# A change to a kernel

A Trainium2 kernel in raw Bass. Each change is traced through the code before it is run; then its result is given, and at the end why.

## The inputs

From the reference program:

~~~python
kernel_name = 'mk_prb_d2_jaxref_r4_1a1d88'
~~~

The reference program's inputs, by name, type and shape:

~~~text
L0_attn_x: float32 [8, 512, 256]
L0_attn_Wq: float32 [256, 256]
L0_attn_Wk: float32 [256, 256]
L0_attn_Wv: float32 [256, 256]
L0_attn_Wg: float32 [256, 256]
L0_attn_Wgt: float32 [256, 16]
L0_attn_Wo: float32 [256, 256]
L0_ffn_gate_w: float32 [256, 8]
L0_ffn_w1: float32 [8, 256, 128]
L0_ffn_w2: float32 [8, 128, 256]
L0_ffn_w3: float32 [8, 256, 128]
L1_attn_W_in: float32 [1024, 256]
L1_attn_conv_w: float32 [512, 1, 4]
L1_attn_conv_b: float32 [512]
L1_attn_W_x: float32 [33, 512]
L1_attn_W_dt: float32 [512, 1]
L1_attn_b_dt: float32 [512]
L1_attn_A_log: float32 [512, 16]
L1_attn_D_param: float32 [512]
L1_attn_W_out: float32 [256, 512]
L1_ffn_gamma_light: float32 [256]
L1_ffn_wq_light: float32 [256, 512]
L1_ffn_wkv_light: float32 [256, 1024]
L1_ffn_wo_light: float32 [512, 256]
L1_ffn_q_routing_token: float32 [256]
L1_ffn_kv_routing_token: float32 [256]
L1_ffn_gamma_heavy: float32 [256]
L1_ffn_wq_heavy: float32 [256, 512]
L1_ffn_wkv_heavy: float32 [1024, 256]
L1_ffn_wo_heavy: float32 [512, 256]
~~~

## The kernel

This version passes the check below. Parts that the changes do not touch are left out, as marked.

~~~python
from contextlib import ExitStack
import numpy as np
import concourse.bass as bass
from concourse import mybir
from concourse.alu_op_type import AluOpType as ALU
F32 = mybir.dt.float32
ACT = mybir.ActivationFunctionType
X_AXIS = mybir.AxisListType.X
P = 128
B, T, D = 8, 512, 256
NT = T // P
ND = D // P
H, HD, CH = 16, 16, 64
HG = 4
E, HID = 8, 128
EG = 2
DI, DS, CONV = 512, 16, 4
NB = DI // P
AH, DH = 8, 64
HIDA = AH * DH
NA = HIDA // P
NQ = 256
# ... lines 23 to 26 left out
class Own:
    def __init__(self, eng, sem):
        self.eng, self.sem, self.n = eng, sem, 0
    def __call__(self, ins):
        ins.then_inc(self.sem, 1)
        self.n += 1
        return self.n
    def need(self, n):
        self.eng.wait_ge(self.sem, n)
    def now(self, ins):
        self.need(self(ins))
# ... lines 38 to 47 left out
def layer0(nc, x, w, scr, PB, const, load_ln_exp):
    ctx = ExitStack()
    with ctx:
        def sb(name, shape):
            return ctx.enter_context(nc.sbuf_tensor(name, [P, *shape], F32))
        Wqk, Wvg, Wsm = sb("Wqk", [ND, 2 * D]), sb("Wvg", [ND, 2 * D]), sb("Wsm", [ND, H + E])
        Wo, W1, W3 = sb("Wo", [ND, D]), sb("W1", [ND, E, HID]), sb("W3", [ND, E, HID])
# ... lines 55 to 58 left out
        tri, bdmask, before = sb("tri", [CH]), sb("bdmask", [CH]), sb("before", [E, E])
        half = sb("half", [P])
        XI = sb("XI", [NT, D])
        X, XN, XT = sb("X", [NT, D]), sb("XN", [NT, D]), sb("XT", [ND, T])
# ... lines 63 to 74 left out
        S, kvm, sdec = sb("S", [2 * NT, D]), sb("kvm", [2, D]), sb("sdec", [D])
# ... lines 76 to 78 left out
        S2 = sb("S2", [NT])
# ... lines 80 to 85 left out
        over = {n: ctx.enter_context(nc.semaphore("a_" + n)) for n in ("x_in", "x1_st", "xn2_st", "s_st")}
        with nc.Block() as block:
            @block.sync
            def _(sp):
                loads = [
                    (Wqk[:, :, 0:D], w["L0_attn_Wq"].rearrange("(k p) n -> p k n", p=P)),
                    (Wqk[:, :, D:2 * D], w["L0_attn_Wk"].rearrange("(k p) n -> p k n", p=P)),
                    (Wvg[:, :, 0:D], w["L0_attn_Wv"].rearrange("(k p) n -> p k n", p=P)),
                    (Wvg[:, :, D:2 * D], w["L0_attn_Wg"].rearrange("(k p) n -> p k n", p=P)),
                    (Wsm[:, :, 0:H], w["L0_attn_Wgt"].rearrange("(k p) n -> p k n", p=P)),
                    (Wsm[:, :, H:H + E], w["L0_ffn_gate_w"].rearrange("(k p) n -> p k n", p=P)),
                    (Wo[:], w["L0_attn_Wo"].rearrange("(k p) n -> p k n", p=P)),
                    (W2[:], w["L0_ffn_w2"].rearrange("e p n -> p e n")),
                    (tok[:], w["L1_ffn_q_routing_token"].rearrange("(o d) -> o d", o=1).broadcast_to([P, D])),
                ]
                for k in range(ND):
                    for dst, name in ((W1, "L0_ffn_w1"), (W3, "L0_ffn_w3")):
                        loads.append((dst[:, k], w[name][:, k * P:(k + 1) * P, :].rearrange("e p n -> p e n")))
                sp.dma_start(XI[:], x[0].rearrange("(t p) d -> p t d", p=P)).then_inc(over["x_in"], 16)
                for dst, src in loads:
                    sp.dma_start(dst, src).then_inc(s["w_in"], 16)
                sp.wait_ge(s["w_in"], 16 * len(loads))
            @block.gpsimd
            def _(pool):
                own = Own(pool, s["own_g"])
                for t, v in ((Qp, 0.0), (Kp, 0.0), (suffix, 1.0), (prefix, 1.0), (chunk0, 1.0),
# ... lines 112 to 117 stand in the diff
                own.now(pool.affine_select(out=suffix[:], in_=suffix[:], compare_op=ALU.is_gt, fill=0.0, base=0,
                                       pattern=[[-1, P]], channel_multiplier=1))
                own.now(pool.affine_select(out=prefix[:], in_=prefix[:], compare_op=ALU.is_ge, fill=0.0, base=0,
                                       pattern=[[1, P]], channel_multiplier=-1))
                for c in range(2):
                    own.now(pool.affine_select(out=tri[c * CH:(c + 1) * CH], in_=tri[c * CH:(c + 1) * CH],
                                           compare_op=ALU.is_ge, fill=0.0, base=0,
                                           pattern=[[1, CH]], channel_multiplier=-1))
                for r in range(4):
                    q = bdmask[32 * r:32 * r + 32]
                    own.now(pool.memset(q, 0.0))
                    own.now(pool.memset(q[:, HD * r:HD * (r + 1)], 1.0))
                own.now(pool.affine_select(out=before[:], in_=before[:], compare_op=ALU.is_gt, fill=0.0, base=0,
                                       pattern=[[1, E], [-1, E]], channel_multiplier=0))
                own.now(pool.memset(suffix[CH:P, 0:CH], 0.0))
                own.now(pool.memset(prefix[0:CH, CH:P], 0.0))
        clear(nc, s)
        ident = const["ident"]
        with nc.Fori(0, B) as b:
          with nc.Block() as block:
            @block.sync
            def _(sp):
                def rows_of(name, t):
                    return scr[name][bass.ds(b, 1), t * P:(t + 1) * P, :].rearrange("o p d -> p (o d)")
                for t in range(NT):
                    if t == NT - 1:
                        sp.wait_ge(s["y_v"], EG * t + 1)
                        sp.dma_start(XI[:], x[bass.ds((b + 1) % B, 1), :, :].rearrange("o (t p) d -> p (o t) d", p=P)) \
                          .then_inc(over["x_in"], 16)
                    sp.wait_ge(s["x1_v"], t + 1)
                    sp.dma_start(rows_of("x1", t), X[:, t]).then_inc(over["x1_st"], 16)
                    sp.wait_ge(s["xn2_v"], t + 1)
                    sp.dma_start(rows_of("xn2", t), XN[:, t]).then_inc(over["xn2_st"], 16)
                sp.wait_ge(s["s_v"], NT)
                sp.dma_start(scr["s"][bass.ds(b, 1), :, :].rearrange("o p t -> p (o t)"), S2[:]) \
                  .then_inc(over["s_st"], 16)
            @block.gpsimd
            def _(pool):
                def power(out, base, after, value):
                    pool.wait_ge(s[after], value)
                    pool.tensor_tensor(out, base, half[:, 0:base.shape[1]], ALU.pow).then_inc(s["pow_g"], 1)
                def gates(t):
                    if t >= 2:
                        pool.wait_ge(s["arg_ps"], 2 * (t - 1))
                    pool.tensor_tensor(gU[:, t % 2], bc(gt[:, t], CH), mid(tri[:], H), ALU.mult) \
                        .then_inc(s["gU_g"], 1)
                def mask_decay(t):
                    pool.wait_ge(s["dec_raw"], 2 * (t + 1))
                    pool.tensor_tensor(dec[:, t], dec[:, t], mid(tri[:], H), ALU.mult).then_inc(s["dec_g"], 1)
                power(rstd[:], ve[:], "var", 1)
                pool.wait_ge(s["gt_v"], 1)
                gates(0)
                gates(1)
                gates(2)
                mask_decay(0)
                gates(3)
                power(rfac[:].rearrange("p t c -> p (t c)"), ssq[:].rearrange("p t c -> p (t c)"), "ssq_v", 1)
                for t in range(1, NT):
                    mask_decay(t)
                for t in range(NT):
                    power(hr[:, t], hs[:, t], "hs_v", t + 1)
                    power(rstd[:, t:t + 1], ve[:, t:t + 1], "var", t + 2)
            @block.tensor
            def _(pe):
                def mm(out, lhsT, rhs, start=True, stop=True):
                    return pe.matmul(out, lhsT, rhs, start=start, stop=stop)
# ... lines 184 to 247 left out
                def outer(t):
# ... lines 249 to 255 left out
                    for c in range(2 if t < NT - 1 else 1):
                        rows = slice(c * CH, (c + 1) * CH)
# ... lines 258 to 288 left out
                for t in range(NT):
# ... lines 290 to 293 left out
                    for c in range(2):
                        rows = slice(c * CH, (c + 1) * CH)
# ... lines 296 to 298 left out
                    for c in range(2):
                        rows, n = slice(c * CH, (c + 1) * CH), 2 * t + c
# ... lines 301 to 324 left out
            def _(act):
# ... lines 326 to 341 left out
                for t in range(NT):
# ... lines 343 to 345 left out
                    for i, dst in enumerate((Qp, Kp)):
                        src = PB[2 + t % 2][:, i * D:(i + 1) * D]
# ... lines 348 to 379 left out
                for t in range(NT):
# ... lines 381 to 387 left out
                    act.activation(OGT[:, :, t * P:(t + 1) * P], PB[0][:, 0:D].rearrange("p (k i) -> p k i", k=ND),
                                   ACT.Copy).then_inc(s["ogT_sb"], 1)
            @block.vector
            def _(dve):
                own = Own(dve, s["own_v"])
                def layernorm_stats(X, t0, t1):
                    for t in range(t0, t1):
                        own(dve.bn_stats(st[:, t], X[:, t]))
                    own.need(own.n)
                    for t in range(t0, t1):
                        own(dve.bn_aggr(mv[:, t], st[:, t]))
                    own.need(own.n)
                    dve.tensor_scalar(ve[:, t0:t1], mv[:, t0:t1, 1], LN_EPS, None, ALU.add).then_inc(s["var"], 1)
                def normalise(X, t):
                    return dve.tensor_scalar(XN[:, t], X[:, t], mv[:, t, 0:1], rstd[:, t:t + 1],
                                             ALU.subtract, ALU.mult)
# ... lines 404 to 410 stand in the diff
                dve.tensor_copy(XT[:, 1], PB[1][:]).then_inc(s["xT_sb"], 1)
                dve.wait_ge(s["sm_ps"], 1)
                dve.tensor_copy(SM[:].rearrange("p t h -> p (t h)"), PB[6][:, 0:NT * (H + E)]).then_inc(s["sm_tm"], 1)
                dve.wait_ge(s["sm_tm"], 1)
                dve.wait_ge(s["glog_a"], 1)
                own.now(dve.tensor_scalar(la[:], SM[:, :, 0:H], 0.0, None, ALU.min))
                own.now(dve.tensor_tensor(le[:], la[:], ll[:], ALU.subtract))
                dve.tensor_scalar(gt[:], le[:], 1.0 / 16.0, None, ALU.mult).then_inc(s["gt_v"], 1)
                own.now(dve.tensor_reduce(gm[:], SM[:, :, H:H + E], X_AXIS, ALU.max))
# ... lines 420 to 488 left out
                def hidden(n):
# ... lines 490 to 493 left out
                    for e in range(4):
                        q = dve.scalar_tensor_tensor(out=HH[:, n % 2, e], in0=PB[3][:, e * HID:(e + 1) * HID],
                                                     scalar=SC[:, t, 4 * g + e:4 * g + e + 1], in1=HS[:, n % 2, e],
                                                     op0=ALU.mult, op1=ALU.mult)
                    q.then_inc(s["h_v"], 1)
                def add_experts(n):
                    t = n // EG
# ... lines 501 to 514 stand in the diff
                dve.wait_ge(s["sc_v"], 1)
                decayed(0)
                state(0)
                for t in range(NT):
                    hidden(EG * t)
# ... lines 520 to 523 left out
                    own.now(dve.tensor_tensor(o, PB[0][:, D:2 * D].rearrange("p (h e) -> p h e", h=H),
                                              bc(ER[:, 1, t], HD), ALU.mult))
                    own.now(dve.tensor_tensor(O[:, t], O[:, t], PB[0][:, 0:D], ALU.add))
                    dve.tensor_scalar(O[:, t], O[:, t], fq[:, t:t + 1], None, ALU.mult).then_inc(s["o_v"], 1)
# ... lines 528 to 535 left out
                    dve.tensor_tensor(O[:, t], O[:, t], SG[:, t], ALU.mult).then_inc(s["og_v"], 1)
# ... lines 537 to 542 left out
                    dve.tensor_tensor(X[:, t], X[:, t], PB[0][:, D:2 * D], ALU.add).then_inc(s["x1_v"], 1)
                    if t < NT - 1:
                        state(t + 1)
                    dve.wait_ge(s["x1_v"], t + 1)
                    layernorm_stats(X, t, t + 1)
                next_input(NT - 1)
          clear(nc, s)
        with nc.Block() as block:
# ... lines 551 to 560 stand in the diff
        s0, es, mins, part = sb("s0", [B, NT]), sb("es", [B, NT]), sb("mins", [B, NT]), sb("part", [B])
        first, kinv, keys = sb("first", [B]), sb("kinv", [P]), sb("keys", [B, NT])
        rows = sb("rows", [P])
        s = {n: ctx.enter_context(nc.semaphore("r_" + n)) for n in
             "s_in const_g es_a mins_v part_v r_ps keys_v rows_ps rows_v stored".split()}
        with nc.Block() as block:
# ... lines 567 to 587 stand in the diff
                for i in range(1, ROUTE_ITERS):
                    pe.wait_ge(s["part_v"], i)
                    pe.matmul(PB[i % 2][:, 0:B], kinv[:], part[:], start=True, stop=True).then_inc(s["r_ps"], 1)
                pe.wait_ge(s["keys_v"], 1)
                pe.transpose(PB[2][0:B * NT, 0:P], keys[:].rearrange("p b t -> p (b t)"), const["ident"][:]) \
# ... lines 593 to 598 stand in the diff
                    if i > 1:
                        dve.wait_ge(s["r_ps"], i - 1)
                    r = first[:] if i == 1 else PB[(i - 1) % 2][:, 0:B]
                    if i == ROUTE_ITERS:
                        dve.tensor_tensor(keys[:], es[:], bc(r, NT), ALU.min).then_inc(s["keys_v"], 1)
                        break
                    dve.tensor_tensor(mins[:], es[:], bc(r, NT), ALU.min).then_inc(s["mins_v"], 1)
                    dve.wait_ge(s["mins_v"], i)
                    dve.tensor_reduce(part[:], mins[:], X_AXIS, ALU.add).then_inc(s["part_v"], 1)
                dve.wait_ge(s["rows_ps"], 1)
                dve.tensor_copy(rows[0:B * NT], PB[2][0:B * NT, 0:P]).then_inc(s["rows_v"], 1)
# ... lines 610 to 613 left out
def layer1(nc, out, w, scr, PB, const, load_ln_exp):
    SLOTS = 3
    NSC = DS * 2
    NQT = NQ // P
# ... lines 618 to 636 left out
    with ExitStack() as ctx:
        def sb(name, shape):
            return ctx.enter_context(nc.sbuf_tensor(name, [P, *shape], F32))
        Win, Wx, Wout = sb("Win", [ND, 2 * DI]), sb("Wx", [NB, 2 * DS + 1]), sb("Wout", [NB, D])
        cw, cb, Wdt, bdt, Dp = sb("cw", [NB, CONV]), sb("cb", [NB]), sb("Wdt", [NB]), sb("bdt", [NB]), sb("Dp", [NB])
        A = sb("A", [NB, DS])
        Wq, Wk, Wv = ([sb(f"W{n}{i}", [ND, HIDA]) for i in range(2)] for n in "qkv")
        Wo = [sb(f"Wao{i}", [NA, D]) for i in range(2)]
        gamma = sb("gamma", [2, ND])
        before = sb("before1", [T + 3 * P])
        half = sb("half1", [NT])
        X = sb("X1", [NT, D])
        XT, XRT = sb("XT1", [ND, T]), sb("XRT", [ND, T])
        XR = sb("XR", [NT, D])
        O, OT = XR[:, 0:2].rearrange("p t d -> p (t d)"), XR[:, 2:4].rearrange("p t d -> p (t d)")
        U, SZ, DEL, DU = (sb(n, [NB, T]) for n in ("U", "SZ", "DEL", "DU"))
# ... lines 653 to 660 left out
        Wxdt = sb("Wxdt", [NB, P])
        DA, HB2, HC = sb("DA", [2, 2, T]), sb("HB", [2, 2, T]), sb("HC", [3, 2, T])
        HB = [HB2[:, 0], HB2[:, 1], XT[:]]
        KR, KC = sb("KR", [T]), sb("KC", [NT])
        ahead, ties = sb("ahead", [NT]), sb("ties", [NT])
        numbers, SelT = sb("numbers", [NQ]), sb("SelT", [NQT, T])
        XG = KR[:].rearrange("p (k q) -> p k q", k=ND)
        ssq, fx = sb("ssq1", [NT]), sb("fx", [NT])
        Q = [sb("Qa0", [4, T]), sb("Qa1", [4, NQ])]
        K, V = ([sb(f"{n}{i}", [4, T]) for i in range(2)] for n in ("Ka", "Va"))
        XN = V[0][:, 0:2].rearrange("p a (c d) -> p (a c) d", d=D)
        act_junk, KJ = sb("act_junk", [2, D]), HC[:, 0]
# ... lines 673 to 754 stand in the diff
                sp.dma_start(scr["ssm"][:], SSM[0:2 * DS + 1]).then_inc(s["ssm_st"], 16)
                sp.wait_ge(s["ssm_st"], 16)
                for st in range(DS):
                    if st >= SLOTS:
                        sp.wait_ge(s["dbu_g"], 2 * (st - SLOTS + 1))
                        sp.wait_ge(s["hc_v"], 2 * (st - SLOTS + 1))
                    sp.dma_start(BC[:, st % SLOTS], scr["ssm"][1 + st:2 * DS + 1:DS, :].unsqueeze(0)
                                 .broadcast_to([P, 2, T])).then_inc(s[f"bc_in{st % SLOTS}"], 16)
                following = bass.ds((b + 1) % B, 1)
                sp.wait_ge(s["av_ps"], 2 * NT)
                sp.dma_start(XN, scr["xn2"][following, :, :].rearrange("o (t p) d -> p (o t) d", p=P)) \
                  .then_inc(over["xn_in"], 16)
                sp.wait_ge(s["pj_ps"], len(proj))
                sp.dma_start(KC[:], scr["key"][following, :, :].rearrange("o p t -> p (o t)")) \
                  .then_inc(over["key_in"], 16)
                sp.dma_start(KR[:], scr["keyrow"][following, :].broadcast_to([P, T])).then_inc(over["key_in"], 16)
                for t in range(NT):
                    sp.wait_ge(s["x_v"], t + 1)
                    sp.dma_start(out[bass.ds(b, 1), t * P:(t + 1) * P, :].rearrange("o p d -> p (o d)"), X[:, t]) \
                      .then_inc(over["out_st"], 16)
# ... lines 775 to 784 left out
            @block.gpsimd
            def _(pool):
                pool.memset(XP[:, :, 0:CONV - 1], 0.0).then_inc(s["pad_g"], 1)
                pool.wait_ge(s["ssq_v"], 1)
                pool.tensor_tensor(fx[:], ssq[:], half[:], ALU.pow).then_inc(s["pow_g"], 1)
                pool.wait_ge(s["rank_v"], 1)
                for t in range(NT):
                    pool.tensor_scalar(Sel[:, t], numbers[:], ahead[:, t:t + 1], None, ALU.is_equal) \
                        .then_inc(s["sel_g"], 1)
                for n in range(NSC + 2):
                    if n < NSC:
                        st, g = divmod(n, 2)
                        bc_loaded(pool, st)
                        if n < 2:
                            pool.wait_ge(s["du_v"], 2 * n + 2)
                        if n >= 3:
                            pool.wait_ge(s["hc_v"], n - 2)
                        pool.tensor_tensor(HB[n % 3], DU[:, 2 * g:2 * g + 2], mid(BC[:, st % SLOTS, 0], 2),
                                           ALU.mult).then_inc(s["dbu_g"], 1)
                    if n == 2:
                        pool.wait_ge(s["skip_v"], NB)
                    if n >= 2 and not added_by_dve(n - 2):
                        add_state(pool, n - 2, "add_g")
            @block.tensor
            def _(pe):
                def mm(out, lhsT, rhs, start=True, stop=True):
                    return pe.matmul(out, lhsT, rhs, start=start, stop=stop)
                pe.wait_ge(over["xn_in"], 16 * (b + 1))
                for t in range(NT):
                    for k in range(ND):
# ... lines 815 to 821 stand in the diff
                            for k in range(ND):
# ... lines 823 to 833 stand in the diff
                q.then_inc(s["ssm_ps"], 1)
# ... lines 835 to 845 stand in the diff
                        if what == "v":
                            q = mm(PB[2 + i % 4][:], XRT[:, k, j * P:(j + 1) * P], Wv[kind][:, k], k == 0, k == ND - 1)
                        elif what == "q" and kind:
                            if j == 0:
                                pe.wait_ge(s["gather_a"], 1)
                            q = mm(PB[2 + i % 4][:, 0:NQ], Wq[1][:, k, j * P:(j + 1) * P], XG[:, k], k == 0, k == ND - 1)
                        else:
                            W = (Wq if what == "q" else Wk)[kind]
                            q = mm(PB[2 + i % 4][:], W[:, k, j * P:(j + 1) * P], XRT[:, k], k == 0, k == ND - 1)
# ... lines 855 to 860 stand in the diff
                            mm(PB[1][:, k * NQ:(k + 1) * NQ], XR[:, t, k * P:(k + 1) * P], Sel[:, t],
                               t == 0, t == NT - 1)
                    for j in range(NQT):
                        for t in range(NT):
                            q = pe.transpose(PB[6 + j][:, t * P:(t + 1) * P], Sel[:, t, j * P:(j + 1) * P], ident[:])
                    q.then_inc(s["gather_ps"], 1)
                def attend(q):
                    m = q
                    if m < ITEMS:
                        par, bank = m % 2, PB[3 + m % 3]
                        rows = slice(DH * par, DH * (par + 1))
# ... lines 872 to 957 left out
            def _(act):
                own = Own(act, s["own_a"])
                def project(i):
                    kind, what, j = projections[i]
                    act.wait_ge(s["pj_ps"], i + 1)
                    dst = {"q": Q, "k": K, "v": V}[what][kind]
                    act.activation(dst[:, j], PB[2 + i % 4][:, 0:dst.shape[2]], ACT.Copy,
                                   scale=DH ** -0.5 if what == "q" else 1.0) \
                        .then_inc(s["pj_a"], 1)
                act.wait_ge(over["xn_in"], 16 * (b + 1))
                for t in range(NT):
                    if t >= 2:
                        act.wait_ge(s["ssq_a"], t - 1)
                    act.activation(act_junk[:, t % 2], XN[:, t], ACT.Square, accum_out=ssq[:, t:t + 1]) \
                        .then_inc(s["ssq_a"], 1)
                act.wait_ge(s["xT_ps"], 1)
                act.activation(XT[:, 0], PB[0][:], ACT.Copy).then_inc(s["xT_sb"], 1)
                for k in range(NB):
                    act.wait_ge(s["in_ps"], k + 1)
                    act.activation(XP[:, k, CONV - 1:], PB[4 + k][:], ACT.Copy)
                    act.activation(DEL[:, k], PB[4 + k][:], ACT.Identity, bias=cb[:, k:k + 1],
                                   scale=cw[:, k, CONV - 1:CONV]).then_inc(s["in_a"], 1)
                act.wait_ge(s["xrT_ps"], 1)
                for k in range(ND):
                    act.activation(XRT[:, k], PB[2 + k][:], ACT.Copy).then_inc(s["xrT_sb"], 1)
# ... lines 983 to 992 stand in the diff
                for g in range(NB // 2):
                    act.wait_ge(s["z_v"], 2 * g + 2)
                    e = DEL[:, 2 * g:2 * g + 2]
# ... lines 996 to 1001 stand in the diff
                        act.wait_ge(s["del_v"], 2 * n + 2)
                    if n >= 2:
                        act.wait_ge(s["scan_v"], n - 1)
                    for j in range(2):
                        q = act.activation(DA[:, n % 2, j, 1:], DEL[:, 2 * g + j, 1:], ACT.Exp,
                                           scale=A[:, 2 * g + j, st:st + 1])
                    q.then_inc(s["dA_a"], 1)
                def attend(q):
# ... lines 1010 to 1026 left out
                    if 0 <= m < ITEMS:
# ... lines 1028 to 1030 left out
                        act.activation(PT[:, m % 2], PB[6 + m % 2][:], ACT.Copy).then_inc(s["pt_a"], 1)
                    if last_of_tile(q - 5):
                        act.wait_ge(s["ot_ps"], tile_of(q - 5) + 1)
                        act.activation(OT, PB[0][:], ACT.Copy).then_inc(s["ot_a"], 1)
                for what, i in plan:
                    if what == "proj":
                        project(i)
                    elif what == "gather":
                        act.wait_ge(s["gather_ps"], 1)
                        act.activation(XG, PB[1][:].rearrange("p (k q) -> p k q", k=ND), ACT.Copy) \
                           .then_inc(s["gather_a"], 1)
                        act.activation(SelT[:, 0], PB[6][:], ACT.Copy).then_inc(s["gather_a"], 1)
                    elif what == "att":
# ... lines 1044 to 1049 stand in the diff
                dve.wait_ge(s["xT_ps"], 1)
                dve.tensor_copy(XT[:, 1], PB[1][:]).then_inc(s["xT_sb"], 1)
                dve.wait_ge(s["ssq_a"], NT)
                dve.tensor_scalar(ssq[:], ssq[:], 1e-24, None, ALU.max).then_inc(s["ssq_v"], 1)
                dve.wait_ge(s["pow_g"], 1)
                dve.wait_ge(over["x_in"], 16 * (b + 1))
                dve.wait_ge(over["xn_in"], 16 * (b + 1))
                for t in range(NT):
                    dve.tensor_scalar(XR[:, t], XN[:, t], fx[:, t:t + 1], D ** 0.5, ALU.mult, ALU.mult) \
                        .then_inc(s["xr_v"], 1)
                dve.wait_ge(s["pad_g"], 1)
                for k in range(NB):
                    dve.wait_ge(s["in_a"], k + 1)
# ... lines 1063 to 1078 left out
                dve.tensor_tensor(ahead[:], ahead[:], ties[:], ALU.add).then_inc(s["rank_v"], 1)
                dve.wait_ge(s["dt_ps"], 1)
                for k in range(NB):
                    dve.tensor_scalar(DU[:, k], PB[0][:], Wdt[:, k:k + 1], bdt[:, k:k + 1], ALU.mult, ALU.add) \
                        .then_inc(s["z_v"], 1)
                for g in range(NB // 2):
                    dve.wait_ge(s["soft_a"], g + 1)
                    pair = slice(2 * g, 2 * g + 2)
                    dve.scalar_tensor_tensor(out=DEL[:, pair], in0=DU[:, pair], scalar=0.0, in1=DEL[:, pair],
                                             op0=ALU.max, op1=ALU.add).then_inc(s["del_v"], 2)
                    dve.wait_ge(s["del_v"], 2 * g + 2)
                    dve.tensor_tensor(DU[:, pair], DEL[:, pair], U[:, pair], ALU.mult).then_inc(s["du_v"], 2)
                dve.wait_ge(s["du_v"], NB)
                for k in range(NB):
                    dve.tensor_scalar(YA[:, k], U[:, k], Dp[:, k:k + 1], None, ALU.mult).then_inc(s["skip_v"], 1)
                dve.wait_ge(s["skip_v"], NB)
# ... lines 1095 to 1100 stand in the diff
                    dve.wait_ge(s["dA_a"], n + 1)
                    dve.wait_ge(s["dbu_g"], n + 1)
                    h = HB[n % 3].rearrange("p j t -> p (j t)")
                    dve.tensor_tensor_scan(h, DA[:, n % 2].rearrange("p j t -> p (j t)"), h, 0.0,
                                           ALU.mult, ALU.add).then_inc(s["scan_v"], 1)
# ... lines 1106 to 1146 left out
                for what, i in plan:
                    if what == "gather":
                        dve.wait_ge(s["gather_ps"], 1)
                        dve.tensor_copy(SelT[:, 1], PB[7][:]).then_inc(s["gather_v"], 1)
                    elif what == "att":
                        attend(i)
                    elif what == "scan":
                        if i < NSC:
                            scan(i)
                        if 0 <= i - 1 < NSC:
                            times_c(i - 1)
                        if 0 <= i - 2 < NSC and added_by_dve(i - 2):
                            add_state(dve, i - 2, "add_v")
                        if i == NSC + 1:
                            gate()
                for t in range(NT):
                    dve.wait_ge(s["y_ps"], t + 1)
                    dve.tensor_tensor(X[:, t], X[:, t], PB[OUT_BANKS[t]][:, 0:D], ALU.add).then_inc(s["x_v"], 1)
          clear(nc, s)
        with nc.Block() as block:
# ... lines 1167 to 1174 stand in the diff
        "x1": nc.dram_tensor("x1_scratch", [B, T, D], F32).ap(),
        "xn2": nc.dram_tensor("xn2_scratch", [B, T, D], F32).ap(),
        "s": nc.dram_tensor("s_scratch", [B, P, NT], F32).ap(),
        "key": nc.dram_tensor("key_scratch", [B, P, NT], F32).ap(),
        "keyrow": nc.dram_tensor("keyrow_scratch", [B, T], F32).ap(),
        "ssm": nc.dram_tensor("ssm_scratch", [2 * DS + 1, T], F32).ap(),
    }
    def load_ln_exp(act):
        act.add_instruction(mybir.InstLoadActFuncSet(name=nc.get_next_instruction_name(), act_func_set_id=LN_EXP_TABLE,
                                                     ins=[], outs=[]))
    with ExitStack() as ctx:
        PB = [ctx.enter_context(nc.psum_tensor(f"bank{i}", [P, 512], F32)) for i in range(8)]
        ident = ctx.enter_context(nc.sbuf_tensor("ident", [P, P], F32))
        made = ctx.enter_context(nc.semaphore("ident_made"))
        with nc.Block() as block:
            @block.gpsimd
            def _(pool):
                pool.memset(ident[:], 0.0).then_inc(made, 1)
                pool.wait_ge(made, 1)
                pool.affine_select(out=ident[:], in_=ident[:], compare_op=ALU.not_equal, fill=1.0, base=0,
                                   pattern=[[-1, P]], channel_multiplier=1).then_inc(made, 1)
                pool.wait_ge(made, 2)
        const = {"ident": ident}
# ... lines 1198 to 1223 left out
~~~

## The check

Each version is built for the chip and then run in the instruction-level simulator with its race detector on. The run must end, and the outputs must be finite and agree with the reference within bounds. A version can fail by a data race, a semaphore race, a deadlock, NaN or inf, wrong values, a read of memory that it has not written, or a refusal by the build. The simulator fills memory that was never written with NaN and refuses most reads of bytes that still belong to an earlier tile.

## Change 1, to the kernel above

~~~diff
--- before.py
+++ after.py
@@ -112,6 +112,9 @@
                              (chunk1, 0.0), (tri, 1.0), (bdmask, 1.0), (before, 1.0), (half, -0.5)):
                     own(pool.memset(t[:], v))
                 own(pool.memset(S[:, 0], 0.0))
+                for i, n in enumerate(("x1_st", "xn2_st", "s_st")):
+                    pool.memset(S2[:, i:i + 1], 0.0).then_inc(over[n], 1)
+                    pool.wait_ge(over[n], 1)
                 own.need(own.n)
                 own.now(pool.memset(chunk0[CH:P], 0.0))
                 own.now(pool.memset(chunk1[CH:P], 1.0))
@@ -404,7 +407,7 @@
                 dve.wait_ge(over["x_in"], 16 * (b + 1))
                 layernorm_stats(XI, 0, NT)
                 dve.wait_ge(s["pow_g"], 1)
-                dve.wait_ge(over["xn2_st"], 16 * NT * b)
+                dve.wait_ge(over["xn2_st"], 16 * NT * b + 1)
                 for t in range(NT):
                     normalise(XI, t).then_inc(s["xn_tm"], 1)
                 dve.wait_ge(s["xT_ps"], 1)
@@ -501,14 +504,14 @@
                     if n % EG:
                         dve.wait_ge(s["y_v"], n)
                     elif n == 0:
-                        dve.wait_ge(over["x1_st"], 16 * NT * b)
+                        dve.wait_ge(over["x1_st"], 16 * NT * b + 1)
                     dve.wait_ge(s["y_ps"], n + 1)
                     dve.tensor_tensor(X[:, t], (X if n % EG else XI)[:, t], PB[1][:, 0:D], ALU.add).then_inc(s["y_v"], 1)
                 def next_input(t):
                     dve.wait_ge(s["pow_g"], 4 + 2 * t)
                     normalise(X, t).then_inc(s["xn2_v"], 1)
                     if t == 0:
-                        dve.wait_ge(over["s_st"], 16 * b)
+                        dve.wait_ge(over["s_st"], 16 * b + 1)
                     dve.wait_ge(s["xn2_v"], t + 1)
                     dve.tensor_tensor_reduce(prod[:, t], XN[:, t], tok[:], 1.0, 0.0, ALU.mult, ALU.add,
                                              S2[:, t:t + 1]).then_inc(s["s_v"], 1)
@@ -551,10 +554,10 @@
             @block.sync
             def _(sp):
                 sp.wait_ge(over["x_in"], 16 * (B + 1))
-                sp.wait_ge(over["x1_st"], 16 * NT * B)
-                sp.wait_ge(over["xn2_st"], 16 * NT * B)
-                sp.wait_ge(over["s_st"], 16 * B)
-def routing(nc, scr, PB, const, load_weights):
+                sp.wait_ge(over["x1_st"], 16 * NT * B + 1)
+                sp.wait_ge(over["xn2_st"], 16 * NT * B + 1)
+                sp.wait_ge(over["s_st"], 16 * B + 1)
+def routing(nc, scr, PB, const, beside):
     with ExitStack() as ctx:
         def sb(name, shape):
             return ctx.enter_context(nc.sbuf_tensor(name, [P, *shape], F32))
@@ -567,21 +570,24 @@
             @block.sync
             def _(sp):
                 sp.dma_start(s0[:], scr["s"][:].rearrange("b p t -> p b t")).then_inc(s["s_in"], 16)
-                load_weights(sp)
+                beside["sync"](sp)
                 sp.wait_ge(s["keys_v"], 1)
                 sp.dma_start(scr["key"][:].rearrange("b p t -> p b t"), keys[:]).then_inc(s["stored"], 16)
                 sp.wait_ge(s["rows_v"], 1)
                 sp.dma_start(scr["keyrow"][:].rearrange("b (t p) -> (b t) p", p=P), rows[0:B * NT]) \
                   .then_inc(s["stored"], 16)
                 sp.wait_ge(s["stored"], 32)
+                beside["keys"](sp)
             @block.gpsimd
             def _(pool):
                 pool.memset(first[:], T / K_FETCH).then_inc(s["const_g"], 1)
                 pool.memset(kinv[:], 1.0 / K_FETCH).then_inc(s["const_g"], 1)
+                beside["gpsimd"](pool)
             @block.scalar
             def _(act):
                 act.wait_ge(s["s_in"], 16)
                 act.activation(es[:], s0[:], ACT.Exp).then_inc(s["es_a"], 1)
+                beside["scalar"](act)
             @block.tensor
             def _(pe):
                 pe.wait_ge(s["const_g"], 2)
@@ -593,6 +599,7 @@
                   .then_inc(s["rows_ps"], 1)
             @block.vector
             def _(dve):
+                beside["vector"](dve)
                 dve.wait_ge(s["es_a"], 1)
                 dve.wait_ge(s["const_g"], 2)
                 for i in range(1, ROUTE_ITERS + 1):
@@ -673,82 +680,86 @@
         YR = act_junk
         nmax, sums, rec = sb("nmax", [3, 4]), sb("sums", [TILES, AH]), sb("rec", [TILES, AH])
         names = """own_v own_a own_g xT_ps xT_sb ssq_a ssq_v pow_g xr_v xrT_ps xrT_sb
-            in_ps in_a conv_v u_a ssm_ps ssm_a ssm_st dt_ps z_v abs_a pad_g soft_a del_v du_v rank_v sel_g gather_ps gather_a gather_v
+            in_ps in_a sz_a conv_v u_a ssm_ps ssm_a ssm_st dt_ps z_v abs_a pad_g soft_a del_v du_v rank_v sel_g gather_ps gather_a gather_v
             bc_in0 bc_in1 bc_in2 dA_a dbu_g scan_v hc_v skip_v add_v add_g
             pj_ps pj_a s_ps max_v exp_a pt_ps pt_a av_ps on_v ot_ps ot_a yo_ps yo_v ym_v y_ps x_v"""
         s = {n: ctx.enter_context(nc.semaphore("b_" + n)) for n in names.split()}
-        over = {n: ctx.enter_context(nc.semaphore("b_" + n)) for n in ("w_in", "x_in", "xn_in", "key_in", "out_st")}
+        over = {n: ctx.enter_context(nc.semaphore("b_" + n)) for n in ("small_in", "w_in", "late_in", "x_in", "xn_in",
+                                                                       "key_in", "out_st")}
         def load_weights(sp):
             rows = "(k p) n -> p k n"
-            loads = [
-                (Win[:], w["L1_attn_W_in"].rearrange(rows, p=P)),
+            small = [
+                (A[:], w["L1_attn_A_log"].rearrange(rows, p=P)),
+                (gamma[:, 0], w["L1_ffn_gamma_light"]),
+                (gamma[:, 1], w["L1_ffn_gamma_heavy"]),
                 (Wx[:], w["L1_attn_W_x"].rearrange(rows, p=P)),
-                (Wout[:], w["L1_attn_W_out"].rearrange(rows, p=P)),
                 (cw[:], w["L1_attn_conv_w"].rearrange("(k p) o n -> p k (o n)", p=P)),
                 (cb[:], w["L1_attn_conv_b"]),
                 (Wdt[:], w["L1_attn_W_dt"]),
                 (bdt[:], w["L1_attn_b_dt"]),
                 (Dp[:], w["L1_attn_D_param"]),
-                (A[:], w["L1_attn_A_log"].rearrange(rows, p=P)),
+            ]
+            projected = [
                 (Wq[0][:], w["L1_ffn_wq_light"].rearrange(rows, p=P)),
                 (Wk[0][:], w["L1_ffn_wkv_light"][:, 0:HIDA].rearrange(rows, p=P)),
                 (Wv[0][:], w["L1_ffn_wkv_light"][:, HIDA:].rearrange(rows, p=P)),
-                (Wo[0][:], w["L1_ffn_wo_light"].rearrange(rows, p=P)),
                 (Wq[1][:], w["L1_ffn_wq_heavy"].rearrange(rows, p=P)),
-                (Wo[1][:], w["L1_ffn_wo_heavy"].rearrange(rows, p=P)),
-                (gamma[:, 0], w["L1_ffn_gamma_light"]),
-                (gamma[:, 1], w["L1_ffn_gamma_heavy"]),
             ]
             for k in range(ND):
                 kv = w["L1_ffn_wkv_heavy"][k * P:(k + 1) * P].rearrange("p (h c d) -> p h c d", c=2, d=DH)
                 for c, dst in enumerate((Wk[1], Wv[1])):
-                    loads.append((dst[:, k].rearrange("p (h d) -> p h d", d=DH), kv[:, :, c]))
-            for dst, src in loads:
-                sp.dma_start(dst, src).then_inc(over["w_in"], 16)
-            loaded.append(16 * len(loads))
-        loaded = []
-        routing(nc, scr, PB, const, load_weights)
-        with nc.Block() as block:
-            @block.sync
-            def _(sp):
-                sp.dma_start(XN, scr["xn2"][0].rearrange("(t p) d -> p t d", p=P)).then_inc(over["xn_in"], 16)
-                sp.dma_start(KC[:], scr["key"][0]).then_inc(over["key_in"], 16)
-                sp.dma_start(KR[:], scr["keyrow"][0:1, :].broadcast_to([P, T])).then_inc(over["key_in"], 16)
-                sp.wait_ge(over["w_in"], loaded[0])
-            @block.gpsimd
-            def _(pool):
-                own = Own(pool, s["own_g"])
-                own(pool.memset(half[:], -0.5))
-                own(pool.memset(DA[:], 0.0))
-                own.now(pool.memset(before[:], 1.0))
-                own.now(pool.affine_select(out=before[:], in_=before[:], compare_op=ALU.is_gt, fill=0.0,
-                                           base=3 * P, pattern=[[-1, T + 3 * P]], channel_multiplier=1))
-            @block.scalar
-            def _(act):
-                act.wait_ge(over["w_in"], loaded[0])
-                act.activation(A[:], A[:], ACT.Exp).then_inc(s["own_a"], 1)
-            @block.vector
-            def _(dve):
-                own = Own(dve, s["own_v"])
-                dve.wait_ge(over["w_in"], loaded[0])
-                dve.wait_ge(s["own_a"], 1)
-                own(dve.tensor_scalar(A[:], A[:], -1.0, None, ALU.mult))
-                own.now(dve.memset(numbers[:], 1.0))
-                own.now(dve.tensor_tensor_scan(numbers[:], numbers[:], numbers[:], -1.0, ALU.mult, ALU.add))
-                for k in range(NB):
-                    own(dve.tensor_copy(Wxdt[:, k], Wx[:, k, 0:1].broadcast_to([P, P])))
-                for i in range(2):
-                    for W in (Wq[i], Wk[i], Wv[i]):
-                        for k in range(ND):
-                            own(dve.tensor_scalar(W[:, k], W[:, k], gamma[:, i, k:k + 1], None, ALU.mult))
-                own.need(own.n)
+                    projected.append((dst[:, k].rearrange("p (h d) -> p h d", d=DH), kv[:, :, c]))
+            late = [
+                (Win[:], w["L1_attn_W_in"].rearrange(rows, p=P)),
+                (Wout[:], w["L1_attn_W_out"].rearrange(rows, p=P)),
+                (Wo[0][:], w["L1_ffn_wo_light"].rearrange(rows, p=P)),
+                (Wo[1][:], w["L1_ffn_wo_heavy"].rearrange(rows, p=P)),
+            ]
+            for loads, sem in ((small, "small_in"), (projected, "w_in"), (late, "late_in")):
+                for dst, src in loads:
+                    sp.dma_start(dst, src).then_inc(over[sem], 16)
+                loaded[sem] = 16 * len(loads)
+            sp.dma_start(XN, scr["xn2"][0].rearrange("(t p) d -> p t d", p=P)).then_inc(over["xn_in"], 16)
+        def load_keys(sp):
+            sp.dma_start(KC[:], scr["key"][0]).then_inc(over["key_in"], 16)
+            sp.dma_start(KR[:], scr["keyrow"][0:1, :].broadcast_to([P, T])).then_inc(over["key_in"], 16)
+            sp.wait_ge(over["late_in"], loaded["late_in"])
+        def set_constants(pool):
+            own = Own(pool, s["own_g"])
+            own(pool.memset(half[:], -0.5))
+            pool.memset(X[:, 0, 0:1], 0.0).then_inc(over["out_st"], 1)
+            pool.wait_ge(over["out_st"], 1)
+            own(pool.memset(DA[:], 0.0))
+            own.now(pool.memset(before[:], 1.0))
+            own.now(pool.affine_select(out=before[:], in_=before[:], compare_op=ALU.is_gt, fill=0.0,
+                                       base=3 * P, pattern=[[-1, T + 3 * P]], channel_multiplier=1))
+        def scale_weights(act):
+            own = Own(act, s["own_a"])
+            act.wait_ge(over["small_in"], loaded["small_in"])
+            own.now(act.activation(A[:], A[:], ACT.Exp))
+            own(act.activation(A[:], A[:], ACT.Copy, scale=-1.0))
+            for k in range(NB):
+                own(act.activation(Wxdt[:, k], Wx[:, k, 0:1].broadcast_to([P, P]), ACT.Copy))
+            act.wait_ge(over["w_in"], loaded["w_in"])
+            for i in range(2):
+                for W in (Wq[i], Wk[i], Wv[i]):
+                    for k in range(ND):
+                        own(act.activation(W[:, k], W[:, k], ACT.Copy, scale=gamma[:, i, k:k + 1]))
+            own.need(own.n)
+        def number(dve):
+            own = Own(dve, s["own_v"])
+            own.now(dve.memset(numbers[:], 1.0))
+            own.now(dve.tensor_tensor_scan(numbers[:], numbers[:], numbers[:], -1.0, ALU.mult, ALU.add))
+        loaded = {}
+        routing(nc, scr, PB, const, {"sync": load_weights, "keys": load_keys, "gpsimd": set_constants,
+                                     "scalar": scale_weights, "vector": number})
         clear(nc, s)
         ident = const["ident"]
         with nc.Fori(0, B) as b:
           with nc.Block() as block:
             @block.sync
             def _(sp):
-                sp.wait_ge(over["out_st"], 16 * NT * b)
+                sp.wait_ge(over["out_st"], 16 * NT * b + 1)
                 sp.dma_start(X[:], scr["x1"][bass.ds(b, 1), :, :].rearrange("o (t p) d -> p (o t) d", p=P)) \
                   .then_inc(over["x_in"], 16)
                 sp.wait_ge(s["ssm_a"], 1)
@@ -815,7 +826,13 @@
                         q = pe.transpose(PB[k][:, t * P:(t + 1) * P], XN[:, t, k * P:(k + 1) * P], ident[:])
                 q.then_inc(s["xT_ps"], 1)
                 pe.wait_ge(s["xT_sb"], 2)
-                for n in range(2 * NB):
+                def scan_in(n):
+                    if n >= NB:
+                        pe.wait_ge(s["in_a"], n - 3)
+                    for k in range(ND):
+                        q = mm(PB[4 + n % 4][:], Win[:, k, n * P:(n + 1) * P], XT[:, k], k == 0, k == ND - 1)
+                    q.then_inc(s["in_ps"], 1)
+                for n in range(NB + 2):
                     if n == NB:
                         for t in range(NT):
                             pe.wait_ge(s["xr_v"], t + 1)
@@ -823,11 +840,7 @@
                                 q = pe.transpose(PB[2 + k][:, t * P:(t + 1) * P], XR[:, t, k * P:(k + 1) * P],
                                                  ident[:])
                         q.then_inc(s["xrT_ps"], 1)
-                    if n >= NB:
-                        pe.wait_ge(s["in_a"], n - 3)
-                    for k in range(ND):
-                        q = mm(PB[4 + n % 4][:], Win[:, k, n * P:(n + 1) * P], XT[:, k], k == 0, k == ND - 1)
-                    q.then_inc(s["in_ps"], 1)
+                    scan_in(n)
                 for k in range(NB):
                     pe.wait_ge(s["u_a"], k + 1)
                     q = mm(PB[1][0:2 * DS + 1], Wx[:, k], U[:, k], k == 0, k == NB - 1)
@@ -835,11 +848,13 @@
                 for k in range(NB):
                     q = mm(PB[0][:], Wxdt[:, k], U[:, k], k == 0, k == NB - 1)
                 q.then_inc(s["dt_ps"], 1)
+                scan_in(NB + 2)
+                scan_in(NB + 3)
                 pe.wait_ge(s["xrT_sb"], 2)
                 def project(i):
                     kind, what, j = projections[i]
                     if i < 4:
-                        pe.wait_ge(s["in_a"], 2 * NB)
+                        pe.wait_ge(s["in_a"], NB + max(i - 1, 0))
                     else:
                         pe.wait_ge(s["pj_a"], i - 3)
                     for k in range(ND):
@@ -855,6 +870,7 @@
                     q.then_inc(s["pj_ps"], 1)
                 def gather():
                     pe.wait_ge(s["ssm_a"], 1)
+                    pe.wait_ge(s["in_a"], 2 * NB)
                     pe.wait_ge(s["sel_g"], NT)
                     for k in range(ND):
                         for t in range(NT):
@@ -983,10 +999,12 @@
                 for k in range(NB):
                     act.wait_ge(s["conv_v"], k + 1)
                     act.activation(U[:, k], DEL[:, k], ACT.Silu).then_inc(s["u_a"], 1)
-                for k in range(NB):
+                load_ln_exp(act)
+                def gate_in(k):
                     act.wait_ge(s["in_ps"], NB + k + 1)
-                    act.activation(SZ[:, k], PB[4 + k][:], ACT.Silu).then_inc(s["in_a"], 1)
-                load_ln_exp(act)
+                    act.activation(SZ[:, k], PB[4 + k][:], ACT.Copy).then_inc(s["in_a"], 1)
+                gate_in(0)
+                gate_in(1)
                 act.wait_ge(s["ssm_ps"], 1)
                 act.activation(SSM[0:2 * DS + 1], PB[1][0:2 * DS + 1], ACT.Copy).then_inc(s["ssm_a"], 1)
                 act.wait_ge(s["u_a"], NB)
@@ -996,6 +1014,7 @@
                     own.now(act.activation(e, DU[:, 2 * g:2 * g + 2], ACT.Abs))
                     own.now(act.activation(e, e, ACT.Exp, scale=-1.0))
                     act.activation(e, e, ACT.Ln, bias=1.0).then_inc(s["soft_a"], 1)
+                    gate_in(2 + g)
                 def decay(n):
                     st, g = divmod(n, 2)
                     if n < 2:
@@ -1044,6 +1063,10 @@
                         attend(i)
                     elif i < NSC:
                         decay(i)
+                        if i == NSC - 1:
+                            act.wait_ge(s["in_a"], 2 * NB)
+                            act.activation(SZ[:], SZ[:], ACT.Silu).then_inc(s["sz_a"], 1)
+                            load_ln_exp(act)
             @block.vector
             def _(dve):
                 own = Own(dve, s["own_v"])
@@ -1095,6 +1118,7 @@
                 def gate():
                     dve.wait_ge(s["add_v"], adds(NSC, True))
                     dve.wait_ge(s["add_g"], adds(NSC, False))
+                    dve.wait_ge(s["sz_a"], 1)
                     for k in range(NB):
                         dve.tensor_tensor(DU[:, k], YA[:, k], SZ[:, k], ALU.mult).then_inc(s["ym_v"], 1)
                 def scan(n):
@@ -1167,8 +1191,9 @@
             @block.sync
             def _(sp):
                 sp.wait_ge(over["xn_in"], 16 * (B + 1))
+                sp.wait_ge(over["x_in"], 16 * B)
                 sp.wait_ge(over["key_in"], 32 * (B + 1))
-                sp.wait_ge(over["out_st"], 16 * NT * B)
+                sp.wait_ge(over["out_st"], 16 * NT * B + 1)
 def build(nc, out, w):
     x = w["L0_attn_x"]
     scr = {
~~~

### Trace

**1. Hunks in order.**
- Layer 0 set-up: pool memsets S2 columns 0..2, each adding 1 to `x1_st`, `xn2_st`, `s_st`.
- Layer 0 loop and tail: waits on those three gain `+ 1`.
- `routing`: takes `beside` and runs five callbacks inside its block.
- Layer 1 set-up: new semaphores `sz_a`, `small_in`, `late_in`. Loads split in three, scaling moves from DVE to ACT, XN loads inside routing, `out_st` is seeded with 1.
- PE: `scan_in`; trips 6 and 7 move behind the `dt_ps` matmuls. `project` waits less on `in_a`; `gather` waits `in_a` 8.
- ACT: SZ is copied raw by `gate_in`. Silu on SZ comes at the last decay, with `sz_a`; `gate()` on DVE waits it.
- Tail: waits on `x_in` and `out_st`.

**2. Seeded semaphores.** Can a DMA wait be met early? `x1_st` is 1 after set-up, and pool waits for it before the block ends. At b = 0 the wait is 1. At b = 1 it is 65, which needs all four stores of 16. At the end it is 16·4·8 + 1 = 513, all 32 stores. Each seed counts in the wait, so no partial DMA meets it. The Trainium skill's DMA page says a DMA semaphore should be 0 at first DMA use and be waited at multiples of 16; the seed departs from that advice, and whether a check enforces it is not shown. S2 has NT = 4 columns, so the index stays inside; later writes by DVE follow the block.

**3. `out_st` seed.** Pool writes X[:, 0, 0:1] in routing's block and waits for it. The first X load is in the loop, after that block and after `sp.wait_ge(over["out_st"], 16 * NT * b + 1)`. Ordered.

**4. Weights.** Does anything read before its load? ACT waits `small_in` before A, Wx and gamma, and `w_in` before Wq, Wk, Wv. SP waits `late_in` in `load_keys`, covering Win, Wout and both Wo. The loop starts after the block. `small` has 9 entries, `projected` 4 + 4, `late` 4; every old entry appears once. `loaded` is filled by the sync body, which the code places before the scalar body. The XN source `scr["xn2"]` was waited for at layer 0's tail. KC and KR load after `stored` reaches 32.

**5. Scaling on ACT.** Exp of A is waited by `own.now` before the copy with scale -1.0. Wx is only read. The weight copies use a [128,1] pointer scale, which the ScalarE page allows for ACTIVATE, and `own.need(own.n)` ends it. `numbers` stays on DVE with waits.

**6. Banks of `scan_in`.** n = 4: `in_a` ≥ 1, PB[4], whose first contents ACT has read. n = 5: ≥ 2, PB[5]. n = 6: ≥ 3, PB[6]. n = 7: ≥ 4, PB[7]. `project`: i = 0 and 1 use PB[2], PB[3] after `xrT_sb` 2; i = 2 waits 5, so `gate_in(0)` has read PB[4]; i = 3 waits 6, so PB[5] is read. `gather` writes PB[6] and PB[7] after `in_a` 8. These banks close.

**7. Deadlock?** ACT does U, `gate_in(0)`, `gate_in(1)`, SSM, then waits `z_v`. DVE gives `z_v` after `dt_ps`; PE reaches that with only `u_a` needed. `gate_in(2)` needs `in_ps` 7, which PE issues after dt with `in_a` ≥ 3. `gate_in(3)` needs 8, again freely reached. No cycle here.

**8. SZ and `sz_a`.** ACT waits its own `in_a` 8, applies Silu, increments `sz_a`; `gate()` at scan item NSC + 1 waits it. Copy then Silu gives the former value. `load_ln_exp` follows for later Exps. Nothing breaks.

**9. Who else uses XT?** The move put two readers of XT after `dt_ps`. The printed alias is `HB = [HB2[:, 0], HB2[:, 1], XT[:]]`, so `HB[2]` is XT, and pool writes it at n = 2 in `pool.tensor_tensor(HB[n % 3], ...)`. Does a wait place this write behind `scan_in(7)`, which reads `XT[:, k]`?

Before the change all eight projections preceded the Wx and Wxdt matmuls on PE. The chain `dt_ps` → `z_v` → `soft_a` → `del_v` → `du_v` then covered every XT read, since matmuls complete in program order. Now `dt_ps` covers only n = 0..5.

**10. The chain by hand.** Pool at n = 0 waits `du_v` 2 and at n = 1 `du_v` 4; at n = 2 it adds only `bc_loaded(pool, 1)`, since `n >= 3` is false. The `skip_v` wait is after the write.
- `du_v` 4 needs `soft_a` 2 at DVE.
- ACT's order is `soft_a` 1, `gate_in(2)`, Abs, Exp, Ln giving `soft_a` 2, then `gate_in(3)`.
- `gate_in(2)` waits `in_ps` NB + 3 = 7: `scan_in(6)` is done.
- `gate_in(3)` waits `in_ps` 8, but only after `soft_a` 2 was issued.

So the pool write is ordered after `scan_in(6)` and not after `scan_in(7)`. The name `bc_loaded` points to `bc_in`, whose body is left out; those DMAs follow `ssm_st` and `ssm_a`, and ACT issues `ssm_a` after `gate_in(1)`, which proves `in_ps` 6 only. Earlier pool waits, `ssq_v` and `rank_v`, belong to work before `dt_ps` is awaited on DVE. A wait on `in_a` 8 by DVE before `soft_a` would itself deadlock.

**11. Would timing hide it?** `scan_in(7)` follows `scan_in(6)` at once on PE, so its values are likely read before pool writes. The overlap is still unordered: a matmul reading XT on PE and a multiply writing XT on Pool, with no semaphore between them. The engines synchronise only through semaphores, as the Trainium skill's architecture page states, and a race detector reports that regardless of the values.

**12. Remaining places.** XN overlays V[0]; PE's projections still come after all `xr_v`, so that alias holds. PB[1] is guarded by `ssm_a`. Early attends using PB[6] and PB[7] depend on the plan, which is left out. The tail's `x_in` ≥ 16·B matches one load per trip.

**13. Weighing.** The seeds depart from advice but their counts are consistent. The XT reuse is a definite missing order, present from the first trip b = 0. The forecast is a data race between `scan_in(7)`'s read of XT and Pool's write of `HB[2]`.

Verdict before the run: it fails with a data race (chance of passing: 12 in 100).

### Result

The version failed with a data race.

~~~text
RaceCondition: Single-core race (core 0)
WRITE(XT1) without proper synchronization with prior op READ(XT1) which is PE instruction #4122, but this WRITE is only synchronized with PE instructions through #4120.
Prior Instruction I-2198 :  PE Matmult out=[dt.float32@bank7_set:[[512, 128], [1, 512]]] in=[dt.float32@XT1_set+512:[[1024, 128], [1, 512]], dt.float32@Win_set+1920:[[2048, 128], [1, 128]]] start_tensor_calc=False stop_tensor_calc=True tile_size=(128, 128) tile_position=(0, 0)  update:S[b_in_ps]++1
Current Instruction I-2002 :  PL TensorTensor wait:S[b_bc_in1]>=16 out=[dt.float32@XT1_set:[[1024, 128], [1, 1024]]] in=[dt.float32@DU_set:[[2048, 128], [1, 1024]], dt.float32@BC_set+1024:[[3072, 128], [0, 2], [1, 512]]] op=AluOpType.mult  update:S[b_dbu_g]++1
~~~

## Trying a fix

Steps 9 and 10 found it: `Win_set+1920` and `bank7` identify PE #4122 as the last matmul of `scan_in(7)`, reading XT. Pool's `HB[2]` write at n = 2 is ordered only through #4120. It needs `in_ps` to reach 2 * NB, waited on just before that write.

~~~diff
--- before.py
+++ after.py
@@ -809,4 +809,6 @@
                         if n < 2:
                             pool.wait_ge(s["du_v"], 2 * n + 2)
+                        if n == 2:
+                            pool.wait_ge(s["in_ps"], 2 * NB)
                         if n >= 3:
                             pool.wait_ge(s["hc_v"], n - 2)
~~~

The eighth `in_ps` increment sits on the last matmul of `scan_in(7)`, so the wait orders Pool after every XT read. PE needs only `in_a` 4 for that projection, which needs nothing from Pool's scan work, so no cycle forms. The count ends at 2 * NB in each trip. What remains is a second fault that this one hid, likely in the left-out attention plan or its banks. Chance of passing: 85 in 100.

The patched version passed the check.

The run confirms that waiting for `in_ps` 2 * NB before Pool's write at n = 2 closes the fault without a deadlock; the patched version was not run on a chip. The patch cures the missing order and gives up only the overlap of that write with the last projection. The possible second fault, which the try placed in left-out lines, was a guess, and the check found none.

## Why change 1 failed

The deciding rule, from the Trainium skill's architecture page, is that engines synchronise only through semaphores and unsynced access to the same memory is a real hazard. Before the change all eight projections preceded the `dt_ps` matmuls on PE, so the chain from `dt_ps` to `du_v` covered every XT read. A chip has the same missing order; whether its timing would corrupt values was not run.

The trace in hindsight. Steps 9 and 10 decided the case, and the run of the patched version bears them out.

Step 10 is false in one aside: "A wait on `in_a` 8 by DVE before `soft_a` would itself deadlock." Placed after the `z_v` increments, such a wait blocks nothing. ACT's loop needs `z_v` 2 and 4, and `gate_in(3)` needs `in_ps` 8, which PE reaches with `in_a` 4. A wait before the `z_v` increments would deadlock.

Step 10 left the body of `bc_loaded` to its name; the message shows `S[b_bc_in1]>=16`. Step 12's attend banks stay with left-out lines. The seeds doubted in step 2 remain in the patched version, so the check accepts them.

To carry over. When matmuls are moved behind a semaphore increment that others used as proof of their completion, list every buffer those matmuls read or write, aliases included, and recount what the wait chain of each later access that conflicts with them still covers.
